# A change to a kernel

A Trainium2 kernel in raw Bass for eight cores. Each change is traced through the code before it is run; then its result is given, and at the end why.

## The inputs

The reference program's inputs, by name, type and shape, before any split over the cores:

~~~text
L0_attn_x: float32 [2, 2048, 256]
L0_attn_Wq: float32 [256, 256]
L0_attn_bq: float32 [256]
L0_attn_Wk: float32 [256, 256]
L0_attn_bk: float32 [256]
L0_attn_Wv: float32 [256, 256]
L0_attn_bv: float32 [256]
L0_attn_Wo: float32 [256, 256]
L0_attn_bo: float32 [256]
L0_attn_W_cross: float32 [16, 16, 16]
L0_attn_shift_weights: float32 [16, 8]
L0_attn_gate: float32 [16]
L0_ffn_w1_w: float32 [1024, 256]
L0_ffn_w1_s: float32 [1024]
L0_ffn_w2_w: float32 [1024, 256]
L0_ffn_w2_s: float32 [1024]
L0_ffn_h1_w: float32 [1024, 1024]
L0_ffn_h1_s: float32 [1024]
L0_ffn_h2_w: float32 [1024, 1024]
L0_ffn_h2_s: float32 [1024]
L0_ffn_w3_w: float32 [256, 1024]
L0_ffn_w3_s: float32 [256]
L0_c: float32 [2, 256]
L0_wmod: float32 [256, 1536]
L1_attn_w_in: float32 [256, 768]
L1_attn_b_in: float32 [768]
L1_attn_sf_w: float32 [768, 3]
L1_attn_sf_b: float32 [768]
L1_attn_f_w1: float32 [3, 64]
L1_attn_f_b1: float32 [64]
L1_attn_freq1: float32 [64]
L1_attn_f_w2: float32 [64, 64]
L1_attn_f_b2: float32 [64]
L1_attn_freq2: float32 [64]
L1_attn_f_w3: float32 [64, 64]
L1_attn_f_b3: float32 [64]
L1_attn_freq3: float32 [64]
L1_attn_f_wout: float32 [64, 256]
L1_attn_filt_bias: float32 [256]
L1_attn_w_out: float32 [256, 256]
L1_attn_b_out: float32 [256]
L1_ffn_wqkv: float32 [2, 256, 1536]
L1_ffn_q_scale: float32 [2, 64]
L1_ffn_k_scale: float32 [2, 64]
L1_ffn_wo: float32 [2, 512, 256]
L1_ffn_ln_g: float32 [2, 256]
L1_ffn_ln_b: float32 [2, 256]
L1_ffn_w1: float32 [2, 256, 1364]
L1_ffn_b1: float32 [2, 1364]
L1_ffn_w2: float32 [2, 682, 256]
L1_ffn_b2: float32 [2, 256]
L1_c: float32 [2, 256]
L1_wmod: float32 [256, 1536]
~~~

## The kernel

This version passes the check below. Parts that the changes do not touch are left out, as marked.

~~~python
import itertools
from contextlib import ExitStack
import numpy as np
import concourse.bass as bass
from concourse import mybir
from concourse.alu_op_type import AluOpType as ALU
F32 = mybir.dt.float32
F32R = mybir.dt.float32r
BF16 = mybir.dt.bfloat16
ACT = mybir.ActivationFunctionType
AX_X = mybir.AxisListType.X
CORES = 8
NB = 2
SPLIT = CORES // NB
P = 128
D = 256
DC = D // P
S = 2048
# ... lines 19 to 22 left out
BIG = 2.0 ** 100
# ... lines 24 to 26 left out
ENDS = [sum(ROWS[:k + 1]) for k in range(SPLIT)]
# ... lines 28 to 57 left out
PI2_HI = float(np.float32(6.28125))
PI2_LO = float(TWO_PI - 6.28125)
ROUND = 1.5 * 2.0 ** 23
PI_IN = float(np.nextafter(np.float32(np.pi), np.float32(0)))
BELOW, ABOVE = 0, 1
HALF = P // 2
# ... lines 64 to 74 left out
def wait(eng, sem, count):
    if count > 0:
        eng.wait_ge(sem, count)
class Core:
    def __init__(self, nc, stack, io):
        self.nc, self.io, self.stack = nc, io, stack
        sb = lambda n, sh, d=F32: stack.enter_context(nc.sbuf_tensor(n, sh, d))
        self.X = sb("X", [P, DC, S])
        self.ones = sb("ones", [P, P])
        self.ident = sb("ident", [P, P])
        self.lower = sb("lower", [P, P], BF16)
        self.lower2 = sb("lower2", [P, 2, P], BF16)
        self.above2 = sb("above2", [P, 2, P], BF16)
        self.below2 = sb("below2", [P, 2, P], BF16)
# ... lines 89 to 92 left out
        self.PS = stack.enter_context(nc.psum_tensor("PS", [P, 8, 512], F32))
# ... lines 94 to 96 left out
        self.o_dram = dram("o_dram", [NH0, HD0 + 1, S])
        self.recip_dram = dram("recip_dram", [NH0, S])
# ... lines 99 to 102 left out
class Weights:
    def __init__(self, core, stack, tag, arrays):
        self.loaded = core.sem(tag + "loaded")
        self.buf, self.moves = {}, []
        for name, shape, sources in arrays:
            buf = stack.enter_context(core.nc.sbuf_tensor(tag + name, shape, F32))
# ... lines 109 to 120 left out
    for at in cols:
# ... lines 122 to 126 left out
def setup(core, H, weights, wm, wm_in):
# ... lines 128 to 132 left out
    net_in, decay_in, zeroed, net_ps, arg_s, sin_s, tap_ps, taps_s, spread_s, kpad_out = (
        core.sem("ft_" + n) for n in "net_in decay_in zeroed net_ps arg sin tap_ps taps spread kpad_out".split())
# ... lines 135 to 137 left out
    with ExitStack() as st:
        sb = lambda n, s, d=F32: st.enter_context(nc.sbuf_tensor(n, s, d))
# ... lines 140 to 151 left out
        with nc.Block() as block:
# ... lines 153 to 166 left out
            def _(pool):
                nc.gpsimd.memset(taps[:], 0.0).then_inc(zeroed, 1)
                nc.gpsimd.memset(core.eps[:], EPS)
                nc.gpsimd.memset(core.ones[:], 1.0 / D)
                nc.gpsimd.memset(core.ident[:], 0.0)
                nc.gpsimd.memset(core.lower[:], 0.0)
                nc.gpsimd.memset(core.lower2[:], 0.0)
                nc.gpsimd.memset(core.above2[:], 0.0)
                nc.gpsimd.memset(core.below2[:], 0.0)
# ... lines 176 to 178 left out
                nc.gpsimd.affine_select(out=core.ident[:], in_=core.ident[:], compare_op=ALU.not_equal, fill=1.0,
                                        base=0, pattern=eye, channel_multiplier=1)
                nc.gpsimd.affine_select(out=core.lower[:], in_=core.lower[:], compare_op=ALU.not_equal, fill=-BIG,
                                        base=0, pattern=eye, channel_multiplier=1)
                nc.gpsimd.affine_select(out=core.mask[:, BELOW], in_=core.mask[:, BELOW], compare_op=ALU.is_ge, fill=1.0,
                                        base=0, pattern=[[1, P]], channel_multiplier=-1)
                nc.gpsimd.affine_select(out=core.mask[:, ABOVE], in_=core.mask[:, ABOVE], compare_op=ALU.is_ge, fill=1.0,
                                        base=0, pattern=[[-1, P]], channel_multiplier=1).then_inc(picked, 1)
                for tile in range(2):
                    rows = slice(HALF * tile, HALF * (tile + 1))
                    pool.wait_ge(picked, 1 + tile)
                    for part in range(2):
                        nc.gpsimd.affine_select(out=core.lower2[rows, part], in_=core.lower2[rows, part], compare_op=ALU.not_equal,
                                                fill=-BIG, base=HALF * part, pattern=eye, channel_multiplier=1)
                        nc.gpsimd.affine_select(out=core.below2[rows, part], in_=core.below2[rows, part], compare_op=ALU.is_ge,
                                                fill=1.0, base=-HALF * part, pattern=[[1, P]], channel_multiplier=-1)
                        op = nc.gpsimd.affine_select(out=core.above2[rows, part], in_=core.above2[rows, part], compare_op=ALU.is_ge,
                                                     fill=1.0, base=HALF * part, pattern=[[-1, P]], channel_multiplier=1)
# ... lines 197 to 312 left out
class Norm:
    def __init__(self, core, st, tag, n, T, src, dst, scale, bias, ring=4):
        self.core, self.n, self.T, self.src, self.dst, self.scale, self.bias, self.ring = core, n, T, src, dst, scale, bias, ring
        self.mean, self.centred, self.squared, self.var, self.logged, self.rstd, self.normed, self.done = (
            core.sem(f"{tag}_{x}") for x in ("mean", "centred", "squared", "var", "logged", "rstd", "normed", "done"))
        sb = lambda name, sh: st.enter_context(core.nc.sbuf_tensor(f"{tag}_{name}", sh, F32))
# ... lines 319 to 326 left out
    def means(self, pe, u):
        wait(pe, self.centred, u - self.ring + 1)
        for c in range(DC):
            mm = self.core.nc.tensor.matmul(self.mean_bank(u), self.core.ones[:], self.src(c, u), start=(c == 0), stop=(c == DC - 1))
        mm.then_inc(self.mean, 1)
    def variances(self, pe, u):
        pe.wait_ge(self.squared, u + 1)
        wait(pe, self.logged, u - self.ring + 1)
        for c in range(DC):
            mm = self.core.nc.tensor.matmul(self.var_bank(u), self.core.ones[:], self.sq[u % 2][:, c], start=(c == 0), stop=(c == DC - 1))
        mm.then_inc(self.var, 1)
    def centre(self, dve, u):
        dve.wait_ge(self.mean, u + 1)
        wait(dve, self.done, u - 3)
# ... lines 341 to 343 left out
    def scale_shift(self, dve, u):
# ... lines 345 to 352 left out
        op.then_inc(self.done, 1)
# ... lines 354 to 364 left out
def layernorm(core, tag, n, T, src, dst, scale, bias, ahead, sync_work=None, pool_work=None, vector_work=None):
    nc = core.nc
    LAG = 2
    with ExitStack() as st:
        norm = Norm(core, st, tag, n, T, src, dst, scale, bias)
        with nc.Block() as block:
# ... lines 371 to 392 left out
            def _(dve):
                pipeline(lambda u: norm.centre(dve, u), lambda u: norm.scale_shift(dve, u))
                if vector_work:
                    dve.wait_ge(norm.done, n)
# ... lines 397 to 411 left out
NH0 = 16
HD0 = D // NH0
HPC = P // HD0
MS0 = HD0 // 2
NBLK = S // P
# ... lines 417 to 421 left out
PAD_ROW = 3 * HD0
STK = PAD_ROW + 1
AUG = STK + N_PARTS
RING = 4
NPT = 3
PAIRS = NBLK // 2
assert AUG <= HALF
# ... lines 429 to 437 left out
class Stacks:
    def __init__(self, core, st):
        sb = lambda n, sh: st.enter_context(core.nc.sbuf_tensor("a0s_" + n, sh, F32R))
        self.core = core
        self.QS, self.KS = [sb("QS0", [P, S])], [sb("KS0", [P, S // 2])]
# ... lines 443 to 445 left out
    def more(self, st):
        sb = lambda n, sh: st.enter_context(self.core.nc.sbuf_tensor("a0s_" + n, sh, F32R))
        self.QS += [sb(f"QS{p}", [P, S]) for p in range(1, RING)]
        self.KS += [sb(f"KS{p}", [P, S // 2]) for p in range(1, RING)]
    def load(self, queue, h, half, done, first=0, end=S):
        at, rows = HALF * half, slice(h * HD0, (h + 1) * HD0)
        by_parity = lambda ap: ap.rearrange("r (e two c) -> two r e c", two=2, c=P)[half]
        spread = lambda ap: ap.rearrange("r (e c) -> r e c", c=P)
        q, k = self.core.qk_parts[0], self.core.qk_parts[1]
        qs, ks = self.QS[h % RING], self.KS[h % RING]
        n, blocks = end - first, slice(first // 2, end // 2)
        queue.dma_start(qs[at:at + 2 * HD0, first:end].bitcast(F32),
                        q[HI:HI + 1, rows, first:end].broadcast_to([2, HD0, n])).then_inc(done, 16)
        for copy, part in enumerate((HI, LO, HI)):
            queue.dma_start(spread(ks[at + copy * HD0:at + (copy + 1) * HD0, blocks].bitcast(F32)),
                            by_parity(k[part, rows, first:end])).then_inc(done, 16)
        queue.dma_start(qs[at + 2 * HD0:at + 3 * HD0, first:end].bitcast(F32), q[LO, rows, first:end]).then_inc(done, 16)
    def constants(self, queue, p, half, pad_row, one_rows):
        at = HALF * half
        spread = lambda ap: ap.rearrange("r (e c) -> r e c", c=P)
        pads = pad_row[:].bitcast(F32).rearrange("r (e two c) -> r two e c", two=2, c=P)[:, half]
        ones, done = one_rows[:].bitcast(F32), self.rows_in[p]
        queue.dma_start(spread(self.KS[p][at + PAD_ROW:at + STK, :].bitcast(F32)), pads).then_inc(done, 16)
        queue.dma_start(self.KS[p][at + STK:at + AUG, :].bitcast(F32), ones).then_inc(done, 16)
        queue.dma_start(self.QS[p][at + PAD_ROW:at + STK, :].bitcast(F32).rearrange("o (a c) -> o a c", a=2), ones).then_inc(done, 16)
def attn0_project(core, H, VV, W, pad_row, one_rows, stacks):
    nc, io, PS = core.nc, core.io, core.PS
    names = "sig mixed bank_full bank_read k_hi q_hi filled pad_in pad_cut bias_s"
    sig, mixed, bank_full, bank_read, k_hi, q_hi, filled, pad_in, pad_cut, bias_s = (
        core.sem("a0p_" + n) for n in names.split())
    parts_out = [core.sem(f"a0p_parts_out{b}") for b in range(2)]
    h_hi, h_lo, w_hi, w_lo = (core.sem("a0p_" + n) for n in "h_hi h_lo w_hi w_lo".split())
    QW, KW_, VW = range(3)
    KI, VI, MI, QI = range(4)
    ITEMS = [(u, x) for u in range(ALL.n) for x in ((KI, VI, MI, QI) if u == 0 else (KI, VI, QI))]
    AT = {item: n for n, item in enumerate(ITEMS)}
    RINGS = 4
    def bank(item, k):
        return PS[:, 2 * (AT[item] % RINGS) + k]
    with ExitStack() as st:
        sb = lambda n, sh, d=F32: st.enter_context(nc.sbuf_tensor("a0p_" + n, sh, d))
        wq, wk, wv, bq, bk, gate, wc, wm = (W.buf[n] for n in "wq wk wv bq bk gate wc wm".split())
        pad = sb("pad", [1, S])
        g = sb("g", [P, DC])
        A = sb("A", [P, DC, P])
        bmix = sb("bmix", [P, DC])
        Hh, Hl = ([sb(f"H_{x}{b}", [P, DC, T0], F32R) for b in range(2)] for x in ("hi", "lo"))
        Wh, Wl = (sb(f"w_{x}", [P, 3, DC, D], F32R) for x in ("hi", "lo"))
        parts = [sb(f"parts{b}", [P, 2, N_PARTS, DC, T0], F32R) for b in range(2)]
        with nc.Block() as block:
            @block.sync
            def _(sp):
                sp.dma_start(pad[:], io["pad_keys"]).then_inc(pad_in, 16)
                for u in range(ALL.n):
                    for w, x in ((1, KI), (0, QI)):
                        sp.wait_ge(bank_read, AT[u, x] + 1)
                        for part in range(N_PARTS):
                            dst = core.qk_parts[w, part].rearrange("(c p) s -> p c s", p=P)[:, :, ALL.at(u)]
                            sp.dma_start(dst, parts[u % 2][:, w, part].bitcast(F32)).then_inc(parts_out[u % 2], 16)
                    if u == 0:
                        sp.wait_ge(pad_cut, 1)
                        sp.wait_ge(filled, 2)
                        for half in range(2):
                            stacks.constants(sp, 0, half, pad_row, one_rows)
# ... lines 510 to 519 left out
            def _(act):
# ... lines 521 to 529 left out
                nc.scalar.copy(pad_row[:], pad[:]).then_inc(pad_cut, 1)
# ... lines 531 to 552 left out
            def _(dve):
# ... lines 554 to 568 left out
                for n, (u, x) in enumerate(ITEMS):
# ... lines 570 to 578 left out
                    elif x == VI:
                        dve.wait_ge(bank_full, n + 1)
                        for j in range(2):
                            dst = VV[:, u * TB + 2 * j:u * TB + 2 * j + 2, :, 0:HD0]
                            op = nc.vector.tensor_copy(dst, bank((u, x), j).rearrange("p (k h f) -> p k h f", k=2, h=NH0))
# ... lines 584 to 597 left out
            def _(pe):
                for n, (u, x) in enumerate(ITEMS):
# ... lines 600 to 611 left out
                                nc.tensor.matmul(bank((u, x), 0)[:, k * D + c * P:k * D + (c + 1) * P], wq[:, c, chunk(k)], A[:, c],
                                                 start=True, stop=True)
                        for c in range(DC):
                            mm = nc.tensor.matmul(bank((u, x), 1)[:, c:c + 1], A[:, c], bq[:, c:c + 1], start=True, stop=True)
                    elif x == VI:
                        for j in range(TB):
                            mm = products(nc, bank((u, x), j // 2)[:, (j % 2) * D:(j % 2 + 1) * D],
                                          [(h(k, chunk(j)), w(VW, k, WHOLE)) for k in range(DC)])
                    else:
                        if x == QI and u == 0:
                            pe.wait_ge(bank_read, AT[0, MI] + 1)
                        for c in range(DC):
                            mm = products(nc, bank((u, x), c), [(w(QW if x == QI else KW_, k, chunk(c)), h(k, WHOLE)) for k in range(DC)])
# ... lines 625 to 632 stand in the diff
    m_in = [core.sem(f"a0s_m_in{b}") for b in range(2)]
    o_out = [core.sem(f"a0s_o_out{b}") for b in range(2)]
    N_IN, N_ROWS, N_MAX, N_OUT = 16 * 10, 16 * 6, 16 * 2, 16 * 4
    OB, SB, P1B = 0, 1, 5
    P1_RING = 3
    SUMS_AT = 0, 1
    def width(q, j, half):
        return P * max(0, min(4 * j + 3, (q - half) // 2) - 4 * j + 1)
    def halves(q, j):
        return sorted((half for half in range(2) if width(q, j, half)), key=lambda half: is_diag(q, j, half))
    def is_diag(q, j, half):
        return q % 2 == half and q // 8 == j
    def first_query(m, qc):
        return max(2 * m * P, qc * T0, QBLK0 * P)
    def is_diag2(m, qc):
        return m >= QBLK0 // 2 and first_query(m, qc) == 2 * m * P
    def s_width(m, qc, half):
        return (qc + 1) * T0 - first_query(m, qc) - P * half * is_diag2(m, qc)
    def first_block(g, kt):
# ... lines 652 to 657 stand in the diff
        SCORES = lambda columns, diag: columns / 2.2 + 20 + 110 * diag
        VALUES = lambda kt: max(460, sum(T0 - P * first_block(g, kt) for g in range(4)) / 2.33 + 250)
        ISSUE, SEEN, TO_VECTOR, CUT, TURN, TURNED, LEAVE, RELOAD = 30, 100, 200, 1750, 250, 3900, 590, 4000
        VECTOR_SOON, SCALAR_SOON = 1200, 900
        first = [(h, q, j, half) for h in range(NH0) for q in range(QBLK0, NBLK) for j in range(q // 8 + 1) for half in halves(q, j)]
        second = [(*s, half) for s in S2 for half in range(2)]
        third = [(h, kt) for h in range(NH0) for kt in range(NBLK)]
        at, tile, dve, act = 0.0, [0.0, 0.0], 0.0, 0.0
        read, written, freed, summed, left, placed, turns = [], [], [], {}, {}, {}, []
        n1 = n2 = n3 = 0
        out = []
        while n1 < len(first) or n2 < len(second) or n3 < len(third) or turns:
            while len(freed) < len(written) // 2:
                h, m, qc = S2[len(freed)]
                behind = PAIRS * h + m - NPT
                if behind >= 0 and behind not in summed or h and (m, qc) == SUMS_AT and PAIRS * h - 1 not in summed:
                    break
                act = max(act, written[2 * len(freed) + 1] + TO_VECTOR, summed.get(behind, 0))
                act += SCALAR(sum(s_width(m, qc, half) for half in range(2))) + 170 * is_diag2(m, qc)
                freed.append(act)
                if h and (m, qc) == SUMS_AT:
                    left[h - 1] = act = max(act, summed[PAIRS * h - 1] + TO_VECTOR) + LEAVE
# ... lines 680 to 683 left out
            if n1 < len(first):
                h, q, j, half = first[n1]
                begin = max(at, slot, tile[half])
                if h < RING:
                    ready.append((begin, 1 if dve - begin < VECTOR_SOON else 5, "p"))
                elif PAIRS * (h - RING + 1) - 1 in summed:
                    begin = max(begin, summed[PAIRS * (h - RING + 1) - 1] + RELOAD)
                    ready.append((begin, 1 if dve - begin < VECTOR_SOON else 5, "p"))
            if n2 < len(second) and second[n2][0] in placed and n2 // 2 - 2 < len(freed):
                h, m, qc, half = second[n2]
                begin = max(at, placed[h], tile[half], freed[n2 // 2 - 2] + SEEN if n2 >= 4 else 0)
                ready.append((begin, 2 if act - begin < SCALAR_SOON else 4, "s"))
            if n3 < len(third):
                h, kt = third[n3]
                last = S2_AT[h, kt // 2, 3]
                if last < len(freed) and (h == 0 or kt or h - 1 in left):
                    ready.append((max(at, freed[last] + SEEN, left[h - 1] + SEEN if h and not kt else 0, *tile), 3, "o"))
            begin, _, what = min(ready)
            if what == "t":
                h = turns.pop(0)[0]
                tile, at = [begin + TURN] * 2, begin + ISSUE
                dve = max(dve, begin + TURN + TO_VECTOR) + VECTOR(P)
                read.append(dve)
                placed[h] = dve + TURNED
                out.append((what, (h,)))
            elif what == "p":
                h, q, j, half = first[n1]
                tile[half], at = begin + SCORES(width(q, j, half), 0), begin + ISSUE
                dve = max(dve, tile[half] + TO_VECTOR) + VECTOR(width(q, j, half))
                read.append(dve)
                out.append((what, first[n1]))
                n1 += 1
                if n1 == len(first) or first[n1][0] != h:
                    dve += 250
# ... lines 718 to 724 stand in the diff
            else:
                h, kt = third[n3]
                tile = [begin + VALUES(kt)] * 2
                at = tile[0] - 50
                if kt % 2:
                    summed[PAIRS * h + kt // 2] = tile[0]
                out.append((what, third[n3]))
                n3 += 1
        return out
    ORDER = order()
    P1 = [key for what, key in ORDER if what in "pt"]
    P1_AT = {key: slot for slot, key in enumerate(P1)}
    tile_of = lambda key: 0 if len(key) == 1 else key[3]
    P1_DONE = {key: sum(tile_of(k) == tile_of(key) for k in P1[:slot + 1]) for slot, key in enumerate(P1)}
    LATE = [slot for slot, key in enumerate(P1) if len(key) > 1 and is_diag(*key[1:])]
    P1_FIRST = {h: next(key for key in P1 if key[0] == h and len(key) > 1) for h in range(NH0)}
    with ExitStack() as st:
        sb = lambda n, sh, d=F32: st.enter_context(nc.sbuf_tensor("a0s_" + n, sh, d))
        stacks.more(st)
        QS, KS = stacks.QS, stacks.KS
        VU = [sb(f"VU{p}", [P, NBLK, HD0 + 1]) for p in range(RING)]
        PT = [sb(f"PT{k}", [P, 2, S]) for k in range(NPT)]
        mx = [sb(f"mx{b}", [P, NBLK, 4]) for b in range(2)]
        neg = [sb(f"neg{b}", [P, NBLK]) for b in range(2)]
        coarse = [sb(f"coarse{b}", [P, NBLK], BF16) for b in range(2)]
# ... lines 750 to 754 left out
        with nc.Block() as block:
            spread = lambda ap: ap.rearrange("r (e c) -> r e c", c=P)
            @block.sync
            def _(sp):
                def maxima(h):
                    sp.wait_ge(m_sb, h + 1)
                    for half in range(2):
                        dst = QS[h % RING][HALF * half + STK:HALF * half + AUG, :].bitcast(F32)
                        sp.dma_start(spread(dst), mrow[h % 2][:].bitcast(F32)).then_inc(m_in[h % 2], 16)
                stacks.load(sp, 0, 0, stacks.first_in[ALL.n - 1], S - T0)
                for h in range(1, RING):
                    for half in range(2):
                        stacks.load(sp, h, half, stack_in[h % RING])
                        stacks.constants(sp, h, half, pad_row, one_rows)
                maxima(0)
                for h in range(NH0):
                    if h + 1 < NH0:
                        maxima(h + 1)
                    if h + RING < NH0:
                        sp.wait_ge(pv_done, PAIRS * (h + 1))
                        for half in range(2):
                            stacks.load(sp, h + RING, half, stack_in[h % RING])
                    sp.wait_ge(o_sb, h + 1)
# ... lines 778 to 782 left out
                for b in range(2):
                    sp.wait_ge(o_out[b], N_OUT * NH0 // 2)
            @block.gpsimd
            def _(pool):
                def unpack(h):
                    wait(pool, pv_done, PAIRS * (h - RING + 1))
                    nc.gpsimd.tensor_copy(VU[h % RING][:], VV[:, :, h, :]).then_inc(vu, 1)
                def split(h):
                    b = h % 2
                    pool.wait_ge(neg_s, h + 1)
                    if h >= 2:
                        pool.wait_ge(p1_ps[0], P1_DONE[h - 2,])
                    nc.gpsimd.tensor_copy(coarse[b][:], neg[b][:]).then_inc(coarse_s, 1)
                    pool.wait_ge(coarse_s, h + 1)
                    nc.gpsimd.tensor_copy(mparts[b][:, HI], coarse[b][:]).then_inc(part_s, 1)
# ... lines 798 to 805 stand in the diff
            def _(dve):
                for b in range(2):
                    nc.vector.memset(mx[b][:], -3e38).then_inc(mx_set, 1)
                    nc.vector.memset(mparts[b][:], 0.0).then_inc(neg_clear, 1)
                nc.vector.memset(late[:], 0.0).then_inc(mx_set, 1)
                dve.wait_ge(mx_set, 3)
                nc.vector.tensor_scalar(late[:, T0 - P:], core.mask[:, ABOVE], -BIG, None, ALU.mult).then_inc(mx_set, 1)
                dve.wait_ge(mx_set, 4)
                dve.wait_ge(neg_clear, 2)
                for slot, key in enumerate(P1):
                    h, ps = key[0], PS[:, P1B + slot % P1_RING]
                    dve.wait_ge(p1_ps[tile_of(key)], P1_DONE[key])
                    if len(key) == 1:
                        wait(dve, m_in[h % 2], N_MAX * (h // 2))
                        nc.vector.tensor_copy(mrow[h % 2][:], ps[0:N_PARTS * NBLK, 0:P]).then_inc(m_sb, 1)
                        dve.wait_ge(m_sb, h + 1)
                        dve.sem_inc(p1_read, 1)
                        continue
                    h, q, j, half = key
                    most, w = mx[h % 2][:, q, 2 * j + half:2 * j + half + 1], width(q, j, half)
                    if is_diag(q, j, half):
                        d = LATE.index(slot)
                        if d >= 2:
                            dve.wait_ge(p1_read, LATE[d - 2] + 1)
                        nc.vector.tensor_tensor_reduce(masked[d % 2][:, 0:w], ps[:, 0:w], late[:, T0 - w:], 1.0, -3e38, ALU.add, ALU.max,
                                                       most).then_inc(p1_read, 1)
                    else:
                        nc.vector.tensor_reduce(most, ps[:, 0:w], AX_X, ALU.max).then_inc(p1_read, 1)
                    if q == NBLK - 1 and j == 1 and half == halves(q, j)[-1]:
                        dve.wait_ge(p1_read, slot + 1)
                        wait(dve, part_s, 2 * (h - 1))
                        nc.vector.tensor_reduce(neg[h % 2][:], mx[h % 2][:], AX_X, ALU.max, negate=True).then_inc(neg_s, 1)
                        dve.wait_ge(neg_s, h + 1)
            @block.scalar
            def _(act):
                stacks.load(act, 0, 1, stacks.first_in[ALL.n - 1], S - T0)
                nc.scalar.preload_act_table_set("exp_and_others")
                def sums(h):
                    act.wait_ge(pv_done, PAIRS * (h + 1))
                    wait(act, o_out[h % 2], N_OUT * (h // 2))
                    nc.scalar.copy(O[h % 2][:], PS[:, OB]).then_inc(o_sb, 1)
                for x, (h, m, qc) in enumerate(S2):
                    for half in range(2):
                        act.wait_ge(s_ps[half], x + 1)
                    wait(act, pv_done, PAIRS * h + m - NPT + 1)
                    lo, at, pt = first_query(m, qc), SB + 2 * (x % 2), PT[(PAIRS * h + m) % NPT]
                    if is_diag2(m, qc):
                        nc.scalar.activation(pt[:, 0, lo:(qc + 1) * T0], PS[:, at, lo - qc * T0:T0], ACT.Exp)
                        lo += P
                        nc.scalar.activation(pt[:, 1, lo:(qc + 1) * T0], PS[:, at + 1, lo - qc * T0:T0], ACT.Exp).then_inc(exp_done, 1)
                    else:
                        nc.scalar.activation(pt[:, :, lo:(qc + 1) * T0], PS[:, at:at + 2, lo - qc * T0:T0], ACT.Exp).then_inc(exp_done, 1)
                    if h and (m, qc) == SUMS_AT:
                        sums(h - 1)
                sums(NH0 - 1)
            @block.tensor
            def _(pe):
                tile = lambda half, k: slice(HALF * half, HALF * half + k)
                def pass1(h, q, j, half):
                    key = h, q, j, half
                    slot = P1_AT[key]
                    if key == P1_FIRST[h]:
                        pe.wait_ge(rows_in[h % RING], N_ROWS)
                    if h == 0:
                        if q % TB == 0 or key == P1_FIRST[h]:
                            pe.wait_ge(stacks.first_in[q // TB], N_IN)
                    elif key == P1_FIRST[h]:
                        pe.wait_ge(stack_in[h % RING], N_IN * (h // RING + (h % RING > 0)))
                    wait(pe, p1_read, slot - P1_RING + 1)
                    ps, w = PS[:, P1B + slot % P1_RING], width(q, j, half)
                    nc.tensor.matmul(ps[:, 0:w], QS[h % RING][tile(half, STK), q * P:(q + 1) * P],
                                     KS[h % RING][tile(half, STK), j * T0:j * T0 + w],
                                     start=True, stop=True).then_inc(p1_ps[half], 1)
                def turn(h):
                    slot = P1_AT[h,]
                    wait(pe, p1_read, slot - P1_RING + 1)
                    pe.wait_ge(part_s, 2 * (h + 1))
                    nc.tensor.transpose(PS[:, P1B + slot % P1_RING, 0:P], mparts[h % 2][:].rearrange("p a q -> p (a q)"),
                                        core.ident[:]).then_inc(p1_ps[0], 1)
                def pass2(h, m, qc, half):
                    x = S2_AT[h, m, qc]
# ... lines 887 to 902 stand in the diff
                    if kt == 0:
# ... lines 904 to 909 stand in the diff
                        if i0 == NBLK // 4:
                            continue
                        mm = nc.tensor.matmul(PS[32 * g:32 * g + HD0 + 1, OB, i0 * P:T0], VU[h % RING][:, kt],
                                              probs[:, g, i0:], start=(kt == 0), stop=(kt >= ends),
                                              skip_group_check=(kt > ends))
                    if half == 1:
                        mm.then_inc(pv_done, 1)
                for what, key in ORDER:
                    {"p": pass1, "t": turn, "s": pass2, "o": values}[what](*key)
def attn0_out(core, wm, wm_in):
    nc, io, PS, X = core.nc, core.io, core.PS, core.X
    T = WINDOW.w
    w_in, sums_in, recip, recip_out, gbo_s, o_ready, o_ps, o_sb, x_done = (
        core.sem("a0o_" + n) for n in "w_in sums_in recip recip_out gbo normed o_ps o_sb x_done".split())
    tile_in = [core.sem(f"a0o_tile_in{b}") for b in range(2)]
    mod_ps, mod_sb, gate_parts, mod_done = (core.sem("a0o_" + n) for n in "mod_ps mod_sb gate_parts mod_done".split())
    mod, MOD = core.mod, 4
    rows = P // NH0
    pieces = lambda ap: ap[:, WIN0:S].rearrange("h (a t) -> h a t", a=rows)
    with ExitStack() as st:
        sb = lambda n, sh, d=F32: st.enter_context(nc.sbuf_tensor("a0o_" + n, sh, d))
# ... lines 931 to 937 left out
        with nc.Block() as block:
# ... lines 939 to 957 left out
            def _(dve):
                dve.wait_ge(sums_in, 16)
                nc.vector.reciprocal(sums[:], sums[:]).then_inc(recip, 1)
                def modulation():
# ... lines 962 to 964 left out
                    for j, w in enumerate((GA, GB)):
                        nc.vector.tensor_scalar(sgn[:, j], mod[:, :, w], 0.0, 2.0, ALU.is_ge, ALU.mult).then_inc(gate_parts, 1)
# ... lines 967 to 989 left out
                def add(u):
                    dve.wait_ge(o_sb, u + 1)
# ... lines 992 to 1000 left out
            def _(pe):
# ... lines 1002 to 1004 left out
                for u in range(WINDOW.n):
                    pe.wait_ge(o_ready, 2 * (u + 1))
                    wait(pe, o_sb, u - 1)
# ... lines 1008 to 1013 left out
            def _(act):
                act.wait_ge(gbo_s, 1)
                for u in range(WINDOW.n):
# ... lines 1017 to 1021 left out
                    op.then_inc(o_sb, 1)
# ... lines 1023 to 1026 left out
        self.half, self.layer, self.o, self.n_k, self.n_out, self.source = half, layer, o, n_k, n_out, source
PAIR_, H1, H2, W3 = range(4)
HALVES = 2
RAW, CUT = 2, 3
class FfnBuffers:
    def __init__(self, core, st):
        io = core.io
        sb = lambda n, sh, d=F32: st.enter_context(core.nc.sbuf_tensor("f0_" + n, sh, d))
# ... lines 1035 to 1040 left out
        for half in range(HALVES):
# ... lines 1042 to 1050 left out
def ffn0(core, H, W):
# ... lines 1052 to 1054 left out
    scales_in, scales, w_cut, x_cut, pair_ps, tanh_s, half_s, gate_s, d_ps, gelu_s, w3_ps, x_done, done_s = (
        core.sem("f0_" + n) for n in
        "scales_in scales w_cut x_cut pair_ps tanh half gate d_ps gelu w3_ps x_done done".split())
# ... lines 1058 to 1060 left out
    for half in range(HALVES):
# ... lines 1062 to 1065 left out
    before = {PAIR_: ("H", DC), H1: (PAIR_, FC), H2: (H1, FC), W3: (H2, FC)}
# ... lines 1067 to 1077 left out
    with ExitStack() as st:
        sb = lambda n, sh, d=F32: st.enter_context(nc.sbuf_tensor("f0_" + n, sh, d))
        s1, s2, sh1, sh2, s3 = (W.scales[n] for n in "s1 s2 sh1 sh2 s3".split())
# ... lines 1081 to 1090 left out
        with nc.Block() as block:
# ... lines 1092 to 1099 left out
            def _(pe):
                def product(out, m, c, t, k0, n_k, done):
# ... lines 1102 to 1110 left out
                    return mm.then_inc(done, 1)
# ... lines 1112 to 1199 left out
    at = WINDOW.at(u)
    return slice(at.start - KEEP0, at.stop - KEEP0)
def kept(u):
    at = WINDOW.at(u)
# ... lines 1204 to 1206 left out
class Strips:
    def __init__(self, core, st):
        self.core = core
        self.n = D // STRIP
        self.buf = [st.enter_context(core.nc.sbuf_tensor(f"strip{k}", [P, STRIP, MOVES, LAGS], F32)) for k in range(STRIPS)]
# ... lines 1212 to 1221 left out
def conv_inputs(core, H, VB, X0, R, W, strips):
    nc, io, PS = core.nc, core.io, core.PS
    T = WINDOW.w
    zeroed, pj_ps, pj_sb, edge_s, tap_s, uc_s, v_s, tr_ps, rr_s, rr2_s, hist = (
        core.sem("ci_" + n) for n in "zeroed pj_ps pj_sb edge tap uc v tr_ps rr rr2 hist".split())
    chunks = [(2, 3, 4, 5) + ((0, 1) if WINDOW.at(u).start >= KEEP0 else ()) for u in range(WINDOW.n)]
    items = [(u, o) for u in range(WINDOW.n) for o in chunks[u]]
    before = [sum(len(c) for c in chunks[:u]) for u in range(WINDOW.n)]
# ... lines 1230 to 1236 left out
    for u in range(WINDOW.n):
        ready = [j for j in range(NJ) if newest(j) < WINDOW.at(u).stop and (u == 0 or newest(j) >= WINDOW.at(u).start)]
        ready.sort(key=newest)
# ... lines 1240 to 1242 left out
    with ExitStack() as st:
        sb = lambda n, sh, d=F32: st.enter_context(nc.sbuf_tensor("ci_" + n, sh, d))
        wi, bi, fb, fw, edge, valid = (W.buf[n] for n in "wi bi fb fw edge valid".split())
# ... lines 1246 to 1248 left out
        with nc.Block() as block:
# ... lines 1250 to 1254 left out
            def _(pe):
# ... lines 1256 to 1262 left out
                def turn(u):
                    pe.wait_ge(v_s, DC * (u + 1))
                    for n, (tile, windows) in enumerate(turns):
                        if tile != u:
                            continue
                        if n >= 2:
                            by = by_dve(n - 2)
                            pe.wait_ge(rr2_s if by else rr_s, sum(by_dve(m) == by for m in range(n - 1)))
# ... lines 1271 to 1347 left out
def long_conv(core, R, strips):
    nc, PS = core.nc, core.PS
    group_done, y_sb, y_out = (core.sem("lc_" + n) for n in "group_done y_sb y_out".split())
    staged = [core.sem(f"lc_staged{k}") for k in range(STRIPS)]
    freed = [core.sem(f"lc_freed{k}") for k in range(STRIPS)]
    SPS = STRIP // QUADS
    SLOTS = D // QUADS
    PARTS = 4
    PER_PART = strips.n // PARTS
    with ExitStack() as st:
        Rs = [st.enter_context(nc.sbuf_tensor(f"lc_R{k}", [P, STRIP, NJ], F32)) for k in range(STRIPS)]
        Y = st.enter_context(nc.sbuf_tensor("lc_Y", [P, SLOTS, OW], F32))
        with nc.Block() as block:
# ... lines 1361 to 1391 left out
            def _(act):
# ... lines 1393 to 1395 left out
                for g in range(strips.n):
# ... lines 1397 to 1402 left out
                    if (g + 1) % PER_PART == 0:
                        part, slots = g // PER_PART, slice((g + 1 - PER_PART) * SPS, (g + 1) * SPS)
                        act.drain().then_inc(y_sb, 1)
                        act.wait_ge(y_sb, part + 1)
# ... lines 1407 to 1409 left out
def conv_out(core, VB, X0):
    nc, io, PS, X = core.nc, core.io, core.PS, core.X
    T = CONV.w
    w_in, gbo_s, z_s, o_ps, o_sb, x_done = (core.sem("co_" + n) for n in "w_in gbo z o_ps o_sb x_done".split())
    y_in = [core.sem(f"co_y_in{b}") for b in range(2)]
    with ExitStack() as st:
        sb = lambda n, sh, d=F32: st.enter_context(nc.sbuf_tensor("co_" + n, sh, d))
# ... lines 1417 to 1421 left out
        with nc.Block() as block:
# ... lines 1423 to 1431 left out
            def _(dve):
# ... lines 1433 to 1442 left out
                for u in range(CONV.n):
                    dve.wait_ge(o_sb, u + 1)
# ... lines 1445 to 1456 left out
            def _(act):
                act.wait_ge(gbo_s, 1)
                for u in range(CONV.n):
# ... lines 1460 to 1463 left out
                    op.then_inc(o_sb, 1)
# ... lines 1465 to 1468 left out
LT = S - LOC0
# ... lines 1470 to 1516 left out
def attn1(core, layer, Y, Yn, W, tab, masks, zero_edge):
    nc, io, PS = core.nc, core.io, core.PS
    tag = f"a1{layer}_"
    pj_ps, raw_s, sqr_s, swap_ps, kss_ps, qss_ps, t1_s, t2_s, kmax, klog, krn, ksum, roped, qmax, qlog, rq_s = (
        core.sem(tag + n) for n in
        "pj_ps raw sqr swap_ps kss_ps qss_ps t1 t2 kmax klog krn ksum roped qmax qlog rq".split())
    v_ps, v_sb, s_ps, mx_s, nb_s, exp_s, rsum_s, norm_s, tr_ps, pt_s, pv_ps, o_sb, wo_ps, y_done, edge_s = (
        core.sem(tag + n) for n in
        "v_ps v_sb s_ps mx nb exp rsum norm tr_ps pt pv_ps o_sb wo_ps y_done edge".split())
# ... lines 1526 to 1528 left out
    with ExitStack() as st:
        sb = lambda n, sh, d=F32: st.enter_context(nc.sbuf_tensor(tag + n, sh, d))
        wqkv, wo, sc, pairsum, swap, headsum = (W.buf[n] for n in "wqkv wo sc pairsum swap headsum".split())
# ... lines 1532 to 1539 left out
        PTb = [sb(f"PT{k}", [P, 2, 2, P]) for k in range(4)]
# ... lines 1541 to 1544 left out
        def slots(att, prj, attend, project, after=None):
# ... lines 1546 to 1564 left out
        with nc.Block() as block:
            @block.tensor
            def _(pe):
                pe.wait_ge(W.loaded, W.all)
                def step(att, prj):
                    def attend(s):
# ... lines 1571 to 1573 left out
                        if s < att.n_units:
# ... lines 1575 to 1578 left out
                            for j in range(2):
# ... lines 1580 to 1582 left out
                                mm = nc.tensor.matmul(out, QT[rows, c, w * P:(w + 1) * P],
                                                      KT[rows, c, (w - 1) * P + ks.start:(w - 1) * P + ks.stop],
                                                      start=False, stop=True, skip_group_check=True)
                            mm.then_inc(s_ps, 1)
# ... lines 1587 to 1638 left out
                    def after(s):
# ... lines 1640 to 1644 left out
                        if g == 0:
                            wait(pe, o_sb, att.q + q // 2)
# ... lines 1647 to 1656 left out
                    if att:
                        n = len(att.queries) * P
                        pe.wait_ge(o_sb, att.q + len(att.queries))
# ... lines 1660 to 1666 left out
            def _(act):
                nc.scalar.preload_act_table_set("natural_log_exp_and_others")
                def step(att, prj):
# ... lines 1670 to 1716 left out
                    def after(s):
                        if s >= OUT_LAG + 2 and (s - OUT_LAG - 2) % 4 == 0:
# ... lines 1719 to 1722 left out
                            nc.scalar.copy(OT[:, :, w * P:(w + 1) * P], PS[:, OB].rearrange("p (c t) -> p c t", c=IC)).then_inc(o_sb, 1)
# ... lines 1724 to 1726 left out
            def _(dve):
                dve.wait_ge(W.loaded, W.all)
                def step(att, prj):
                    def attend(s):
                        if s == 0:
                            dve.wait_ge(rq_s, att.u + 1)
                        if s < att.n_units:
                            n = att.units + s
                            dve.wait_ge(s_ps, n + 1)
# ... lines 1736 to 1802 left out
def ffn1(core, layer, Y, H, W, zero_edge):
    nc, io, PS, X = core.nc, core.io, core.PS, core.X
    tag = f"f1{layer}_"
    ag_ps, gelu_s, hid_s, hid_cut, w2_ps, y_done, out_s, edge_s, h_hi, h_lo, w_hi, w_lo = (
        core.sem(tag + n) for n in "ag_ps gelu hid hid_cut w2_ps y_done out edge h_hi h_lo w_hi w_lo".split())
# ... lines 1808 to 1811 left out
    with ExitStack() as st:
        sb = lambda n, sh, d=F32: st.enter_context(nc.sbuf_tensor(tag + n, sh, d))
        w1, w2, b1, b2 = (W.buf[n] for n in "w1 w2 b1 b2".split())
# ... lines 1815 to 1931 left out
def local_layers(core):
    nc, io, mod = core.nc, core.io, core.mod
    zeroed, tab_in, pad_in, masked, edge_s = (core.sem("ll_" + n) for n in "zeroed tab_in pad_in masked edge".split())
    with ExitStack() as st:
        sb = lambda n, sh, d=F32: st.enter_context(nc.sbuf_tensor(n, sh, d))
# ... lines 1937 to 1939 left out
        pads = sb("pads", [P, LT])
# ... lines 1941 to 1947 left out
        def load(sp):
            sp.dma_start(pads[:], io["local_pads"].broadcast_to([P, LT])).then_inc(pad_in, 16)
# ... lines 1950 to 1959 left out
        def prepare(dve):
# ... lines 1961 to 1965 left out
            for k in (BELOW, ABOVE):
                nc.vector.tensor_tensor(masks[:, 1:, k * P:(k + 1) * P], windows(core.mask[:, k]),
                                        pads[:, k * P:(NW - 1 + k) * P].rearrange("p (w t) -> p w t", t=P), ALU.max).then_inc(masked, 1)
# ... lines 1969 to 1975 left out
        for layer, (src, dst) in enumerate(((Y, Z), (Z, Y))):
            tiles = FFN_TILES[layer]
            with nc.cleanup_on_exit():
                attn1(core, layer, src, dst, attn_w[layer], tab, masks, zero_edge)
                with ExitStack() as inner:
                    W = ffn1_weights(core, inner, layer)
                    H = inner.enter_context(nc.sbuf_tensor(f"H{3 + layer}", [P, DC, tiles.n * tiles.w], F32))
                    layernorm(core, f"ln{4 + layer}", tiles.n, tiles.w, lambda c, u: shifted(dst, c, tiles.at(u)),
                              lambda c, u: H[:, c, u * tiles.w:(u + 1) * tiles.w],
                              lambda c: lgb[:, layer, 0, c:c + 1], lambda c: lgb[:, layer, 1, c:c + 1], W,
                              attn_w[layer + 1].start if layer + 1 < DEPTH else None)
                    ffn1(core, layer, dst, H, W, zero_edge)
def program(nc, io):
    with ExitStack() as stack:
        core = Core(nc, stack, io)
        X, mod = core.X, core.mod
        modulated = lambda layer, w_scale, w_shift: (lambda c: mod[:, layer, w_scale, c:c + 1],
                                                     lambda c: mod[:, layer, w_shift, c:c + 1])
        def norm(tag, tiles, H, modulation, ahead):
            at = lambda buf: lambda c, u: buf[:, c, tiles.at(u)]
            layernorm(core, tag, tiles.n, tiles.w, at(X), at(H), *modulation, ahead)
        with nc.cleanup_on_exit(), nc.sbuf_tensor("wm", [P, 2, DC, 6 * D], F32) as wm:
            wm_in = core.sem("wm_in")
            with ExitStack() as st:
                VV = st.enter_context(nc.sbuf_tensor("VV", [P, NBLK, NH0, HD0 + 1], F32))
                pad_row = st.enter_context(nc.sbuf_tensor("pad_row", [1, S], F32R))
                one_rows = st.enter_context(nc.sbuf_tensor("one_rows", [AUG - STK, S // 2], F32R))
                stacks = Stacks(core, st)
                with ExitStack() as inner:
                    W = attn0_project_weights(core, inner)
                    H = inner.enter_context(nc.sbuf_tensor("H", [P, DC, S], F32))
                    setup(core, H, W, wm, wm_in)
                    attn0_project(core, H, VV, W, pad_row, one_rows, stacks)
                attn0_scores(core, VV, pad_row, one_rows, stacks)
            attn0_out(core, wm, wm_in)
        with nc.cleanup_on_exit():
            with ExitStack() as st:
                W = FfnBuffers(core, st)
                H = st.enter_context(nc.sbuf_tensor("H1", [P, DC, S], F32))
                norm("ln1", WINDOW, H, modulated(0, CB, SB_), W)
                ffn0(core, H, W)
        with nc.cleanup_on_exit():
            with ExitStack() as st:
                VB = st.enter_context(nc.sbuf_tensor("VB", [P, DC, S - OLDEST], F32))
                X0 = st.enter_context(nc.sbuf_tensor("X0", [P, DC, S - KEEP0], F32))
                R = st.enter_context(nc.sbuf_tensor("R", [P, D, NJ], F32))
                strips = Strips(core, st)
                with ExitStack() as inner:
                    W = conv_inputs_weights(core, inner)
                    H = inner.enter_context(nc.sbuf_tensor("H2", [P, DC, S - WIN0], F32))
# ... lines 2026 to 2035 left out
def filter_positions():
    f32 = np.float32
# ... lines 2038 to 2043 left out
def rotary_tables(end):
    f32 = np.float32
    half = np.arange(0, HD1, 2, dtype=f32)
    t = np.maximum(np.arange(LOC0, S) - (S - end), 0).astype(f32)
    angle = t[:, None] * (1 / f32(10000) ** (half / f32(HD1))).astype(f32)[None]
    base = ((half + f32(0.4 * HD1)) / f32(1.4 * HD1)).astype(f32)
    power = ((t - S // 2) / f32(P // 2)).astype(f32)
    scale = base[None] ** power[:, None]
    cos, sin = np.cos(angle), np.sin(angle)
    up = f32(LN_SCALE ** 0.5)
    tables = np.stack([cos * scale * (8 * up), sin * scale * (8 * up), cos / scale * up, sin / scale * up]).transpose(0, 2, 1)
    sign = np.array([1, -1, 1, -1], f32)[:, None, None]
    return np.tile(np.concatenate([sign * tables, tables], 1), (1, P // HD1, 1)).astype(f32)
def stretch_constants(k):
    end = ENDS[k]
    pad = np.arange(S) < S - end
    window = np.array([newest(j) for j in range(NJ)])[None] - STRIDE * np.arange(P)[:, None]
    return {"pad_keys": np.where(pad, np.float32(-BIG), np.float32(0))[None],
            "valid": (window >= S - end).astype(np.float32),
            "edge": np.tile((np.arange(SPLIT) != k).astype(np.float32)[None], (P, 1)),
            "local_pads": pad[LOC0:].astype(np.float32)[None],
            "tables": rotary_tables(end)}
def head_matrices():
    head = np.arange(P) // HD1
    other_half = np.arange(P) ^ (HD1 // 2)
    return {"pairsum": (head[:, None] == head[None]).astype(np.float32),
            "swap": (np.arange(P)[:, None] == other_half[None]).astype(np.float32),
            "headsum": (head[:, None] == np.arange(2)[None]).astype(np.float32)}
def layout_shared(d):
    o = {"wmod": np.stack([d["L0_wmod"], d["L1_wmod"]])}
    for n in ("Wk", "Wv", "Wo"):
        o[n.lower() + "T"] = d["L0_attn_" + n].T
    o["wq"] = d["L0_attn_Wq"]
    for n in ("bq", "bk", "bv", "bo"):
        o[n] = columns(d["L0_attn_" + n])
    cross, shift = np.zeros((DC, P, P), np.float32), np.zeros((DC, P, P), np.float32)
    for h in range(NH0):
# ... lines 2081 to 2108 left out
    w2 = np.zeros((depth, HC * P, D), np.float32)
    w2[:, :HID] = F("w2")
    o["l_w2"] = w2.reshape(depth, HC, P, D).transpose(0, 2, 1, 3)
    b1 = np.zeros((depth, 2, HC * P), np.float32)
# ... lines 2113 to 2116 left out
def layout_core(d, core):
    batch, k = divmod(core, SPLIT)
    x = np.zeros((D, S), np.float32)
# ... lines 2120 to 2122 left out
def kernel(**inputs):
# ... lines 2124 to 2134 left out
    out = np.empty((NB, S, D), np.float32)
# ... lines 2136 to 2139 left out
~~~

## The check

Each version is built for the chip and then run in the instruction-level simulator with its race detector on. The run must end, and the outputs must be finite and agree with the reference within bounds. A version can fail by a data race, a semaphore race, a deadlock, NaN or inf, wrong values, a read of memory that it has not written, or a refusal by the build. The simulator fills memory that was never written with NaN and refuses most reads of bytes that still belong to an earlier tile.

## Change 1, to the kernel above

~~~diff
--- before.py
+++ after.py
@@ -625,8 +625,8 @@
                     mm.then_inc(bank_full, 1)
 def attn0_scores(core, VV, pad_row, one_rows, stacks):
     nc, io, PS = core.nc, core.io, core.PS
-    names = "neg_clear vu mx_set p1_read neg coarse part m_sb exp_done pv_done o_sb"
-    neg_clear, vu, mx_set, p1_read, neg_s, coarse_s, part_s, m_sb, exp_done, pv_done, o_sb = (
+    names = "neg_clear vu mx_set p1_read neg coarse part m_sb exp_done cleared pv_done o_sb"
+    neg_clear, vu, mx_set, p1_read, neg_s, coarse_s, part_s, m_sb, exp_done, cleared, pv_done, o_sb = (
         core.sem("a0s_" + n) for n in names.split())
     p1_ps, s_ps = ([core.sem(f"a0s_{n}{half}") for half in range(2)] for n in ("p1_ps", "s_ps"))
     stack_in, rows_in = stacks.stack_in, stacks.rows_in
@@ -652,6 +652,8 @@
         return next(i for i in range(NBLK // 4 + 1) if 4 * i + g >= max(kt, QBLK0))
     S2 = [(h, m, qc) for h in range(NH0) for m in range(PAIRS) for qc in range(4) if (qc + 1) * T0 > 2 * m * P]
     S2_AT = {key: x for x, key in enumerate(S2)}
+    DIAG2 = [key for key in S2 if is_diag2(*key[1:])]
+    N_CLEARED = {(h, m): 2 * sum(key[:2] <= (h, m) for key in DIAG2) for h in range(NH0) for m in range(PAIRS)}
     def order():
         VECTOR = lambda columns: columns / 0.96 + 150
         SCALAR = lambda columns: columns / 1.2 + 170
@@ -718,7 +720,7 @@
                     turns.append((h, dve + CUT))
             elif what == "s":
                 h, m, qc, half = second[n2]
-                tile[half], at = begin + SCORES(s_width(m, qc, half), is_diag2(m, qc)), begin + ISSUE
+                tile[half], at = begin + SCORES(s_width(m, qc, half), 0), begin + ISSUE
                 written.append(tile[half])
                 out.append((what, second[n2]))
                 n2 += 1
@@ -798,8 +800,18 @@
                     nc.gpsimd.tensor_tensor(mparts[b][:, LO], neg[b][:], coarse[b][:], ALU.subtract).then_inc(part_s, 1)
                 for h in range(RING):
                     unpack(h)
+                def clear_late(h, m, qc):
+                    pool.wait_ge(exp_done, S2_AT[h, m, qc] + 1)
+                    for half in range(2):
+                        x = PT[(PAIRS * h + m) % NPT][:, half, (2 * m + half) * P:(2 * m + half + 1) * P]
+                        nc.gpsimd.affine_select(out=x, in_=x, compare_op=ALU.is_ge, fill=0.0, base=0, pattern=[[1, P]],
+                                                channel_multiplier=-1).then_inc(cleared, 1)
+                split(0)
                 for h in range(NH0):
-                    split(h)
+                    for key in [key for key in DIAG2 if key[0] == h]:
+                        if key[1] == PAIRS // 2 and h + 1 < NH0:
+                            split(h + 1)
+                        clear_late(*key)
                     if RING <= h + 2 < NH0:
                         unpack(h + 2)
             @block.vector
@@ -887,16 +899,11 @@
                     if m == 0 and qc == 0 and half == 0:
                         pe.wait_ge(m_in[h % 2], N_MAX * (h // 2 + 1))
                     wait(pe, exp_done, x - 1)
-                    diag = is_diag2(m, qc)
                     lo = (qc + 1) * T0 - s_width(m, qc, half)
                     ps = PS[:, SB + 2 * (x % 2) + half, lo - qc * T0:T0]
-                    if diag:
-                        for part in range(2):
-                            nc.tensor.matmul(ps[:, 0:P], core.lower2[tile(half, HALF), part], core.below2[tile(half, HALF), part],
-                                             start=(part == 0), stop=True, skip_group_check=True)
                     nc.tensor.matmul(ps, KS[h % RING][tile(half, AUG), m * P:(m + 1) * P],
                                      QS[h % RING][tile(half, AUG), lo:(qc + 1) * T0],
-                                     start=not diag, stop=True, skip_group_check=diag).then_inc(s_ps[half], 1)
+                                     start=True, stop=True).then_inc(s_ps[half], 1)
                 def values(h, kt):
                     m, half = divmod(kt, 2)
                     y = PAIRS * h + m
@@ -904,6 +911,8 @@
                         pe.wait_ge(vu, h + 1)
                         wait(pe, o_sb, h)
                     pe.wait_ge(exp_done, S2_AT[h, m, 3] + 1)
+                    if half == 0:
+                        wait(pe, cleared, N_CLEARED[h, m])
                     probs = PT[y % NPT][:, half].rearrange("p (i g c) -> p g i c", g=4, c=P)
                     for g in range(4):
                         i0, ends = first_block(g, kt), 4 * first_block(g, 0) + g
~~~

### Trace

1. Hunks in order.
- Names: one new semaphore `cleared`; 12 names, 12 targets.
- `DIAG2` and `N_CLEARED[h, m]`: the S2 keys on the diagonal, and two counts per key.
- `order()`: a diagonal score costs no extra 110 ns.
- gpsimd: `clear_late` writes PT in place. `split(0)` moves ahead of the loop, and `split(h + 1)` now sits inside head h's clears at m = PAIRS // 2.
- pass2: the mask matmuls go, and the score matmul has `start=True` in banks 1 to 4.
- `values`: a new wait on `cleared` at half 0.

2. Which m are in `DIAG2`? NBLK = 16 and PAIRS = 8. T0 is 512: `late[:, T0 - P:]` and the 512-column banks suit it, as do four qc over S = 2048. S2 keeps (h, 0, 0) with no QBLK0 filter. Its width is 512 - 128·QBLK0, which must be positive, so QBLK0 is at most 3. The definition of QBLK0 is left out. For m ≥ QBLK0/2 exactly one qc, m // 2, has `first_query == 2 * m * P`. So m = 4 is always in `DIAG2`, and `split(h + 1)` is reached for h = 0..14. With `split(0)`, all 16 splits are issued.

3. Is the right triangle cleared? PT holds keys on partitions and queries on columns. KS half `half`, block m, is key block 2m + half, and the cleared slice is query block 2m + half. The affine value is column minus partition; where it is negative the fill 0.0 goes in. That drops query < key, the same triangle where `below2` got its 1.0. It is a selection, so whatever was there is replaced.

4. Were those bytes written first? Half 0 of a diagonal item writes from `lo = 2mP`; half 1 writes from `lo + P`. Both cleared blocks lie inside. Column block 2m of half 1 is never written, but `first_block(g, kt)` starts at max(kt, QBLK0), so `values` does not read it. The operand is a [128, 128] fp32 SBUF tile on GpSimd, with no PSUM; setup uses the same instruction form.

5. Exp to clear: `pool.wait_ge(exp_done, S2_AT[h, m, qc] + 1)`. The diagonal item has two activations and only the second increments. ScalarE's queue is strict FIFO, and the increment counts items in S2 order, so half 0 is finished as well. Later qc write other columns of the same PT.

6. Clear to read: `wait(pe, cleared, N_CLEARED[h, m])`. With QBLK0 = 2, m = 1..7 are diagonal: (0,0) gives 0, (0,1) gives 2, (0,7) gives 14, (1,0) gives 14, (15,7) gives 224. Only Pool increments, in that order. The Trainium skill states that a Pool instruction completes when all eight cores are done, though consecutive instructions are no barrier between cores. Each core runs in order, so instruction N cannot complete after N + 1, and the count is sound. The two clears touch disjoint bytes. kt odd follows kt even on PE and is covered by the same wait.

7. Reuse of PT: the exp of y waits for `pv_done` of y - 3. That comes after `values`, which waited for the clear. Write after read and write after write are both closed.

8. PSUM: without the mask, the score matmul opens and closes its own group with `start=True`. Half 0 and half 1 use different row tiles but banks SB + 2(x%2) and the next one, never one bank. `wait(pe, exp_done, x - 1)` still guards reuse. The removed block carried no wait or increment.

9. Can the exponent overflow on unmasked entries? Pass 1 takes its maximum under the causal mask, so a later key may exceed it. For ordinary queries, inf needs a gap above 88. A pad query in a diagonal block that also holds a real later key has maximum about -2^100, so its unmasked entry is exp(about 2^100), an inf in PT until the clear. It needs S - end off a multiple of 128; ROWS is left out. The select removes that value before any matmul. This stays open only as a transient.

10. Pool order against PE order: is there a cycle? `values(h, 8)` waits for the clear of (h, 4). That sits behind `split(h + 1)`, which waits for `neg_s >= h + 2`, which needs every pass1 of head h + 1. If ORDER put `values(h, 8)` before the last pass1 of head h + 1, PE would hang. The planner does not model this wait, so the times matter.

11. Estimate with QBLK0 = 2, time from the end of pass1(h) on VectorE. Pass1(h+1) has 43 reductions over 133 blocks: 17.7 + 6.45 = 24.2 µs, plus 0.28 for the turn. Its last matmul can start three slots earlier, near 22.5 µs. The turn starts at about 1.75 µs and `placed` is near 6.6 µs. ScalarE then does m = 0..4: 112 blocks, 11.95 µs, plus 16·170 and 4·170 ns, 15.35 µs in all. Exp of (h, 4, 3) ends no sooner than about 22.2 µs, so `values(h, 8)` is ready near 22.3 with no stalls.

12. Those bounds are close, so stalls decide. Scores have two buffers: refill costs about 0.55 µs plus up to 1 µs behind a `values` group, against about 1 µs of cover. Pass1 has three slots and priority 1 once VectorE is about to starve. So ScalarE slips more, which moves `values(h, 8)` later. Heads after 0 also pay `LEAVE` = 590 before m = 4. The order probably holds, but the printed lines do not prove it, since the slot computation is left out.

13. The other direction: `turn(h + 1)` needs `split(h + 1)`, hence exp of (h, 3, 1), near 18 µs, against a turn near 26 µs. Ample. DVE's `wait(dve, part_s, 2 * (h - 1))` needs only splits up to h - 2. `unpack(h + 2)` now follows head h's clears; it waits for `pv_done` 8(h - 1), and its reader is two heads later. No cycle there.

14. Weighing: data order, triangle, counts and PSUM flags close. The first possible failure is the hang of step 10, should ORDER place `values(h, 8)` too early; the transient inf of step 9 is second. The riskiest new access is the in-place clear between exp and PE, closed by `wait(pe, cleared, N_CLEARED[h, m])`. The forecast is that the version passes, with a real doubt over the hang.

Verdict before the run: it passes the check (chance of passing: 62 in 100).

### Result

The version produced NaN or inf.

~~~text
NonfiniteError: dt.float32@PS_set+1408:[[4096, 128], [1, 128]]_acted has 1792 nonfinite elements, 10.9375%
~~~

## Trying a fix

Step 9 found it. Offset 1408 is bank 2, column 384: half 1's diagonal `ACT.Exp`; 1792 = 16 · 112 fits pad queries times real keys. The `start=True` line exposes them. Zeroing pad queries' `PAD_ROW` keeps their maxima ordinary and their sums nonzero.

~~~diff
--- before.py
+++ after.py
@@ -461,5 +461,5 @@
                             by_parity(k[part, rows, first:end])).then_inc(done, 16)
         queue.dma_start(qs[at + 2 * HD0:at + 3 * HD0, first:end].bitcast(F32), q[LO, rows, first:end]).then_inc(done, 16)
-    def constants(self, queue, p, half, pad_row, one_rows):
+    def constants(self, queue, p, half, pad_row, one_rows, real=None):
         at = HALF * half
         spread = lambda ap: ap.rearrange("r (e c) -> r e c", c=P)
@@ -468,5 +468,7 @@
         queue.dma_start(spread(self.KS[p][at + PAD_ROW:at + STK, :].bitcast(F32)), pads).then_inc(done, 16)
         queue.dma_start(self.KS[p][at + STK:at + AUG, :].bitcast(F32), ones).then_inc(done, 16)
-        queue.dma_start(self.QS[p][at + PAD_ROW:at + STK, :].bitcast(F32).rearrange("o (a c) -> o a c", a=2), ones).then_inc(done, 16)
+        if real is None:
+            real = self.QS[0][PAD_ROW:STK, :].bitcast(F32)
+        queue.dma_start(self.QS[p][at + PAD_ROW:at + STK, :].bitcast(F32), real).then_inc(done, 16)
 def attn0_project(core, H, VV, W, pad_row, one_rows, stacks):
     nc, io, PS = core.nc, core.io, core.PS
@@ -504,8 +506,9 @@
                             sp.dma_start(dst, parts[u % 2][:, w, part].bitcast(F32)).then_inc(parts_out[u % 2], 16)
                     if u == 0:
-                        sp.wait_ge(pad_cut, 1)
+                        sp.wait_ge(pad_cut, 2)
                         sp.wait_ge(filled, 2)
                         for half in range(2):
-                            stacks.constants(sp, 0, half, pad_row, one_rows)
+                            stacks.constants(sp, 0, half, pad_row, one_rows, pad[:])
+                        sp.wait_ge(stacks.rows_in[0], 16 * 6)
                     sp.wait_ge(parts_out[u % 2], 64 * (u // 2 + 1))
                     if u + 1 < ALL.n:
@@ -529,4 +532,6 @@
                 act.wait_ge(pad_in, 16)
                 nc.scalar.copy(pad_row[:], pad[:]).then_inc(pad_cut, 1)
+                act.wait_ge(pad_cut, 1)
+                nc.scalar.activation(pad[:], pad[:], ACT.Exp).then_inc(pad_cut, 1)
                 for n, (u, x) in enumerate(ITEMS):
                     b = u % 2
~~~

`ACT.Exp` turns `pad` into 0 for pad queries and 1 for real ones, so both passes see ordinary scores there. No buffer is added. `pad_cut` reaches 2; the `rows_in[0]` wait counts six DMAs, so `pad` is not released early and `QS[0]` can be copied. Risks are hidden uses of `pad`, an ordinary gap above 88, and the hang of step 10. Passing is more likely than not. Chance of passing: 68 in 100.

The patched version passed the check.

The run confirms that an ordinary pad-query maximum removes the inf, and that the planned order finishes; it was not run on a chip. The patch cures the source and keeps `clear_late`. "The `start=True` line exposes them" is inexact: removing the `lower2` and `below2` matmuls does. `sp` now waits on `rows_in[0]` before its later work. An ordinary gap above 88 stays unguarded. No run tested a hunk alone.

## Why change 1 failed

The deciding rule is the check's "NaN or inf"; the run shows that it is applied to an activation's own result, not only to the kernel's outputs. Before the change, `lower2` and `below2` added -`BIG` to those scores in PSUM ahead of the exp. On a chip (not run), `clear_late` replaces exactly query < key before `values` reads, so likely only the checker objects.

The trace in hindsight. Step 9 had the mechanism: "its unmasked entry is exp(about 2^100), an inf in PT until the clear". It then set it aside with "The select removes that value before any matmul" and "stays open only as a transient". The assumption was that only what reaches a matmul counts, although the check lists "NaN or inf" as a failure of its own, beside "wrong values". The clear waits on `exp_done`, so the inf always exists first wherever a diagonal block mixes pad and real positions. That was reason to rank it ahead of the hang.

Step 14 put the possible hang of step 10 first and the inf second, and forecast a pass. The patched version keeps the same Pool order, planner and `cleared` waits and ran to the end, so no hang appears there.

To carry over. When a causal mask moves from before the exp to after it, work out the largest unmasked score against the masked maximum, pad queries included. An inf that is later overwritten still fails a check that inspects an activation's own output.
